# A change to a kernel

A Trainium2 kernel in raw Bass. Each change is traced through the code before it is run; then its result is given, and at the end why.

## The inputs

From the reference program:

~~~python
kernel_name = 'mk_conv_preact_d1_conv_nhwc768_r2_8650c2'
_drawn_inputs = setup_inputs
def setup_inputs(seed: int=0):
    np.random.seed(seed)
    _w = jnp.asarray
    def _rec_inputs():
        import jax
        import jax.numpy as jnp
        _gk = jax.random.key(seed)
        x = -0.0002221 + 1 * jax.random.normal(jax.random.fold_in(_gk, 1), (8, 32, 32, 384), jnp.float32)
        return x
    x = _rec_inputs()
    def _L0_conv_setup():
        import jax, jax.numpy as jnp
        import numpy as np
        DIM = 384
        NUM_BLOCKS = 4
        BLOCK = DIM // NUM_BLOCKS
        SCALE = 0.02
        def _block_mul(t, w):
            return jnp.einsum('...bd,bdk->...bk', t, w)
        key = jax.random.key(seed)
        ks = jax.random.split(key, 7)
        x = jax.random.normal(ks[0], (8, 32, 32, DIM), dtype=jnp.float32)
        w1 = SCALE * jax.random.normal(ks[1], (2, NUM_BLOCKS, BLOCK, BLOCK), dtype=jnp.float32)
        b1 = SCALE * jax.random.normal(ks[2], (2, NUM_BLOCKS, BLOCK), dtype=jnp.float32)
        w2 = SCALE * jax.random.normal(ks[3], (2, NUM_BLOCKS, BLOCK, BLOCK), dtype=jnp.float32)
        b2 = SCALE * jax.random.normal(ks[4], (2, NUM_BLOCKS, BLOCK), dtype=jnp.float32)
        lim = 1.0 / np.sqrt(DIM)
        bias_w = jax.random.uniform(ks[5], (DIM, DIM), minval=-lim, maxval=lim, dtype=jnp.float32)
        bias_b = jax.random.uniform(ks[6], (DIM,), minval=-lim, maxval=lim, dtype=jnp.float32)
        return {'x': x, 'w1': w1, 'b1': b1, 'w2': w2, 'b2': b2, 'bias_w': bias_w, 'bias_b': bias_b}
    _L0_conv_all = _L0_conv_setup()
    _L0_conv_in = {k: v for k, v in _L0_conv_all.items() if k in ('w1', 'b1', 'w2', 'b2', 'bias_w', 'bias_b')}
    del _L0_conv_all
    return {'x': x, 'L0_conv_w1': _L0_conv_in['w1'], 'L0_conv_b1': _L0_conv_in['b1'], 'L0_conv_w2': _L0_conv_in['w2'], 'L0_conv_b2': _L0_conv_in['b2'], 'L0_conv_bias_w': _L0_conv_in['bias_w'], 'L0_conv_bias_b': _L0_conv_in['bias_b']}
def setup_inputs(seed=0):
    import zlib
    import numpy as np
    out = dict(_drawn_inputs(seed))
    spreads = {}
    factors = {'L0_conv_b1': 8.0}
    for name, (base, spread) in spreads.items():
        noise = np.random.default_rng([zlib.crc32(name.encode()), seed]).standard_normal(out[name].shape)
        drawn = base * np.exp(spread * noise) if base else spread * noise
        out[name] = jnp.asarray(drawn.astype(out[name].dtype))
    for name, factor in factors.items():
        out[name] = (out[name] * factor).astype(out[name].dtype)
    return out
~~~

## The kernel

This version passes the check below. Parts that the changes do not touch are left out, as marked.

~~~python
import numpy as np
import concourse.bass as bass
from concourse import mybir
from contextlib import ExitStack
BATCHES, SIDE, CH = 8, 32, 384
BLOCKS, BC = 4, 96
GROUP = 12
TILES = 8
NT = 3
KT = NT + 1
# ... lines 11 to 16 stand in the diff
    for kind in range(2):
        for j in range(2):
            first = kind == 0 and j == 0
            for kw in range(17):
                c = np.cos(2 * np.pi * kw * w / SIDE) / ROOT
                s = -np.sin(2 * np.pi * kw * w / SIDE) / ROOT
                t = width[kind, 2 * j:2 * j + 2]
                half = np.sqrt(0.5)
# ... lines 25 to 44 left out
    height = np.zeros((SIDE, 16, 2))
    height[:, 0, 0] = 1
    height[:, 0, 1] = (-1.0) ** kh
    for q in range(1, 16):
        height[:, q, 0] = np.sqrt(2) * np.cos(2 * np.pi * kh * q / SIDE)
        height[:, q, 1] = np.sqrt(2) * np.sin(2 * np.pi * kh * q / SIDE)
    height /= ROOT
    hgt = np.zeros((2, TILES, 2, 2, 4, 4, SIDE))
    rows = height.reshape(SIDE, TILES, 2, 2)
# ... lines 54 to 59 stand in the diff
    xib = np.zeros_like(xia)
    for t in range(TILES):
        for j in range(2):
            q = 2 * t + j
            for x in range(2):
                for part in range(2):
                    xf[part, 0, t, j, x, part, x] = height[:, q, 0]
                    xia[part, x, :, part, t, j, x] = height[:, q, 0]
                    if q == 0:
                        xf[part, 1, t, j, x, part, x] = height[:, 0, 1]
                        xi[part, x, :, part, 64 + x] = height[:, 0, 1]
# ... lines 71 to 90 stand in the diff
    block3 = np.zeros((128, 128))
    for a in range(128):
        for b in range(128):
# ... lines 94 to 99 left out
H_SCALE = 32.0
Z_EVAC = 2.0 ** -7
H_EVAC = 1 / H_SCALE
G_EVAC = 2.0 ** -12
W_TOP = 8.0
TAB, TAB16 = {}, {}
TABW = TAB16W = 0
# ... lines 107 to 113 stand in the diff
    width, hgt, xf, xi, inv, const = fourier_tables()
    own, block3 = group_tables()
    tab = np.zeros((128, TABW))
    tab16 = np.zeros((128, TAB16W))
    def put(name, a):
        table, place = (tab, TAB) if name in TAB else (tab16, TAB16)
        table[:a.shape[0], place[name][0]:place[name][1]] = a.reshape(a.shape[0], -1)
# ... lines 121 to 125 left out
    inv = H_SCALE * inv.transpose(1, 0, 2)
# ... lines 127 to 136 left out
    mark_a = mark.copy()
    mark_a[1, 0, 0, 0, 15] = 1
    mark_a[2, :, :, 0, 15] = 1
    mark_a[2, 0, 0, 0, 15] = 0
# ... lines 141 to 148 stand in the diff
    return tab, np.stack([high, low], axis=1), marks.astype(np.float16)
def spectral_block_kernel(nc, x, w1, b1, b1h, w2, w2t, b2, bias_wt, bias_b, tab_d, tab16_d, marks_d, out):
    f32 = mybir.dt.float32
    f16 = mybir.dt.float16
# ... lines 153 to 155 left out
    AX = mybir.AxisListType
    ctx = ExitStack()
    with ctx:
        def sb(name, shape, dt=f32):
            return ctx.enter_context(nc.sbuf_tensor(name, shape, dt))
        def sem(name):
            return ctx.enter_context(nc.semaphore(name))
        x_sb = [sb(f"x_sb{p}", [128, TILES, CH]) for p in range(2)]
        yraw = sb("yraw", [128, NT, 2, 512])
        y = [sb(f"y{p}", [128, 2, KT, 2, 512], f16) for p in range(2)]
# ... lines 166 to 172 stand in the diff
        tab = sb("tab", [128, TABW])
        tab16 = sb("tab16", [128, 2, TAB16W], f16)
        w1R = sb("w1R", [128, 2, BLOCKS, 2, BC], f16)
        w1I = sb("w1I", [128, 2, BLOCKS, 2, BC], f16)
# ... lines 177 to 186 stand in the diff
        qv = sb("qv", [128, NT + 1])
        var = sb("var", [128, NT])
# ... lines 189 to 195 stand in the diff
        peaks2 = sb("peaks2", [128, 3])
        power = sb("power", [128, 2])
        s1 = sb("s1", [128, 1])
# ... lines 199 to 214 left out
        w2T = view(g_words, 1536, BC, BLOCKS, 2, BC + 3)
        banks = [ctx.enter_context(nc.psum_tensor(f"bank{i}", [128, 512], f32)) for i in range(8)]
        y_bank = banks[0:2]
        b_bank = banks[2:5]
        c_bank = banks[5:8]
        def rho_bank(j, more):
# ... lines 221 to 230 stand in the diff
        width_in = sem("width_in")
        consts_in = sem("consts_in")
# ... lines 233 to 256 left out
        y_raw = sem("y_raw")
        y_sq = sem("y_sq")
# ... lines 259 to 264 left out
        z_prod, zh_ready, zl_ready = sem("z_prod"), sem("zh_ready"), sem("zl_ready")
        spec_prod = sem("spec_prod")
# ... lines 267 to 280 stand in the diff
            return tab16[0:rows, :, TAB16[name][0]:TAB16[name][1]]
        width = T("width").rearrange("k (a m) -> k a m", a=2)
# ... lines 283 to 289 stand in the diff
        rowscale = T("rowscale")
        coef = T("coef")
        def w1_loads():
            for q in range(3):
                for ri in range(2):
                    yield w1raw[q:128:4, 0:3, ri, :], w1[ri, 0:3].rearrange("b (i q) n -> q i b n", q=3)[q]
# ... lines 296 to 301 left out
        def w2_loads():
# ... lines 303 to 307 left out
            for row in range(2):
                yield w2raw[BC + 1 + row:BC + 2 + row, :, 0, :], bias_b.rearrange("(o b n) -> o b n", o=1, b=BLOCKS)
            for blk in range(BLOCKS):
                yield w2T[:, blk, 0, BC:BC + 1], b2[0, blk, :].rearrange("(n o) -> n o", o=1)
        def bias_loads():
            for q in range(3):
                yield biasraw[q:128:4, :, :], bias_wt[0:288, :].rearrange("(b i q) n -> q i b n", q=3, b=3)[q]
# ... lines 315 to 339 stand in the diff
                    w2f[0:BC + 3].rearrange("k b a n -> k (b a n)"), w2scale[0:BC + 3, :])
        block = ctx.enter_context(nc.Block())
        @block.sync
        def _(sp):
            def load(b, p):
                for h in range(2):
                    sp.dma_start(x_sb[p][:, 4 * h:4 * h + 4, :].rearrange("p t c -> p (t c)"),
                                 x[b, :, h * 4 * CH:(h + 1) * 4 * CH]).then_inc(x_loaded[p][h], 16)
# ... lines 348 to 351 left out
            for dst, src in w1_loads():
                sp.dma_start(dst, src).then_inc(w1_in, 16)
            sp.dma_start(tab[:, WIDTH_COLS:TABW], tab_d[:, WIDTH_COLS:TABW]).then_inc(consts_in, 16)
            sp.wait_ge(zeroed, N_ZERO)
            with nc.allow_non_contiguous_dma(reason="one column of 96 per block"):
                for dst, src in w2_loads():
                    sp.dma_start(dst, src).then_inc(w2_in, 16)
            for dst, src in bias_loads():
                sp.dma_start(dst, src).then_inc(bias_in, 16)
            sp.dma_start(tab16[:, :, :], tab16_d).then_inc(tables_in, 16)
            for dst, src in b1_loads():
                sp.dma_start(dst, src).then_inc(b1_in, 16)
            load(1, 1)
            for dst, src in mark_loads():
                sp.dma_start(dst, src).then_inc(marks_in, 16)
# ... lines 367 to 386 left out
            for h in range(2):
                sp.wait_ge(stored[h], 16 * BATCHES + 16 * TILES // 2)
        @block.tensor
        def _(pe):
            def mm(o, lhsT, rhs, start, stop, **kw):
                return nc.tensor.matmul(o, lhsT, rhs, start=start, stop=stop, **kw)
            def p1(b, p, m, first=False):
                h, ct = m // NT, m % NT
                if m >= 2 or not first:
                    pe.wait_ge(y_raw, Y_ITEMS * b + m - 1)
                if m == 0 and not first:
                    pe.wait_ge(dve_step, NSTEP * (b - 1) + VAR_READ)
# ... lines 399 to 402 left out
                for i in range(4):
                    t = 4 * h + i
                    src = x_sb[p][:, t, 128 * ct:128 * ct + 128]
                    last = mm(y_bank[m % 2][:, 128 * i:128 * i + 128], src, width[:, 0 if t == 0 else 1, :], True, True)
                last.then_inc(y_prod, 1)
# ... lines 408 to 410 left out
            def mean(b):
                pe.wait_ge(y_raw, Y_ITEMS * (b + 1))
                pe.wait_ge(dve_step, NSTEP * b + MEANS)
                group_mean(mc, 0).then_inc(mean_prod, 1)
            def variance(b):
                pe.wait_ge(dve_step, NSTEP * b + MOMENTS)
                group_mean(qv, 8).then_inc(var_prod, 1)
            def mm3(o, S, W, start, stop, **kw):
                mm(o, S[0], W[0], start, False, **kw)
                mm(o, S[0], W[1], False, False, **kw)
                return mm(o, S[1], W[0], False, stop, **kw)
            def c1(b, p, first):
# ... lines 423 to 427 left out
                for u in range(9):
# ... lines 429 to 437 left out
                    bank = b_bank[u % 3]
                    if u < 8:
                        half, t = u // 4, u % 4
                        for k in range(2):
                            blk = 2 * half + k
# ... lines 443 to 472 stand in the diff
                pe.wait_ge(zl_ready, 9 * b + u + 1)
                rows = BC if u in SHORT_UNITS else 128
                table = xf if u == 8 else height[:, :, int(u in SHORT_UNITS), :]
                mm3(c_bank[u % 3][0:rows, 0:CH], [table[:, s, 0:rows] for s in range(2)],
                    [z[:, s, u, :] for s in range(2)], True, True).then_inc(spec_prod, 1)
            def p4(b, p, more, first):
                for j in range(10):
                    if j == 4:
                        c2_bias(b, p, 0 if more else 2, more, first)
                    if j == 3 and more:
                        pe.wait_ge(y_raw, Y_ITEMS * (b + 2))
# ... lines 484 to 488 left out
                    elif j > 4:
                        pe.wait_ge(rhoh_ready, 10 * b + j - 4)
                        pe.wait_ge(rhol_ready, 10 * b + j - 4)
# ... lines 492 to 494 left out
                    bank = rho_bank(j, more)
                    if j < 8:
                        K = BC if j in SHORT_UNITS else 128
                        for c in range(4):
                            last = mm3(bank[0:BC, 128 * c:128 * c + 128], [r[0:K, s, j, BC * c:BC * c + BC] for s in range(2)],
                                       [heightT[0:K, s, int(j in SHORT_UNITS), :] for s in range(2)], True, True)
                    else:
                        for c in range(2):
                            blk = 2 * (j - 8) + c
                            last = mm3(bank[0:BC, 132 * c:132 * c + 132], [r[:, s, 8, BC * blk:BC * blk + BC] for s in range(2)],
                                       [xi[:, s, :] for s in range(2)], True, True)
                    last.then_inc(rho_prod, 1)
# ... lines 507 to 547 stand in the diff
            def image(b, p, more=True, first=False):
                c1(b, p, first)
# ... lines 550 to 560 left out
                pe.wait_ge(rhoh_ready, 10 * b + 10)
                pe.wait_ge(rhol_ready, 10 * b + 10)
# ... lines 563 to 570 stand in the diff
                    if gi == 1 and more:
                        mean(b + 1)
                    if gi == 3 and more:
                        variance(b + 1)
                p6(b, range(EARLY, TILES))
# ... lines 576 to 582 left out
            for k in range(2):
                for blk in range(BLOCKS):
                    M = BC + 3 if k == 0 else BC
                    last = mm(c_bank[k][0:M, 96 * blk:96 * blk + 96], w2T[:, blk, k, 0:M], w2raw[0:BC, blk, 1, :], True, True)
                last.then_inc(w2_prod, 1)
# ... lines 588 to 593 left out
        def _(pool):
# ... lines 595 to 599 left out
            def all_peak(own, over_all):
                nc.gpsimd.partition_all_reduce(over_all, own, 128, bass.bass_isa.ReduceOp.max).then_inc(peak_reduced, 1)
# ... lines 602 to 618 left out
            (high, rest), src, scale = w2_parts
            do(nc.gpsimd.tensor_scalar(src, src, scale, None, ALU.mult))
            do(nc.gpsimd.tensor_copy(high, src))
            nc.gpsimd.tensor_tensor(rest, src, high, ALU.subtract).then_inc(w2_ready, 1)
        @block.scalar
        def _(act):
# ... lines 625 to 639 stand in the diff
            def y_high(b, p, ct):
                act.wait_ge(dve_step, NSTEP * b + CENTRED)
# ... lines 642 to 659 stand in the diff
                    nc.scalar.activation(z[:, 0, u, :], b_bank[u % 3][:, 0:CH], ACT.Copy, scale=Z_EVAC).then_inc(zh_ready, 1)
                r_high(b, 0)
                for m in range(8):
                    if more and m < Y_ITEMS:
                        y_copy(b + 1, m)
                    r_high(b, m + 1)
                    if first and m == 1:
# ... lines 667 to 686 stand in the diff
                g_high(b, 0, more)
                if more:
# ... lines 689 to 694 left out
                for gi in range(4, 7):
                    if more:
                        y_high(b + 1, 1 - p, gi - 4)
# ... lines 698 to 704 stand in the diff
                square(0, ct)
            std(0)
            for s in range(2):
                act.wait_ge(w1r_ready, s + 1)
                nc.scalar.activation(w1I[:, s, :, 1, :], w1R[:, s, :, 0, :], ACT.Copy).then_inc(w1i_ready, 1)
                nc.scalar.activation(w1I[:, s, :, 0, :], w1R[:, s, :, 1, :], ACT.Copy, scale=-1.0).then_inc(w1i_ready, 1)
# ... lines 711 to 718 left out
        def _(dve):
            def stat(b, k):
                dve.wait_ge(dve_step, NSTEP * b + k)
# ... lines 722 to 779 stand in the diff
                flat = "k a m -> k (a m)"
                low(y[p][:, 1, ct, :, :].rearrange(flat), yraw[:, ct, :, :].rearrange(flat), rstd[:, ct:ct + 1],
                    y[p][:, 0, ct, :, :].rearrange(flat)).then_inc(yl_ready, 1)
            def spectrum_sum(b, u):
                rows = BC if u in SHORT_UNITS else 128
                dve.wait_ge(spec_prod, 9 * b + u + 1)
                nc.vector.scalar_tensor_tensor(out=rsum[0:rows, u, :], in0=c_bank[u % 3][0:rows, 0:CH], scalar=H_EVAC,
                                               in1=b1s[0:rows, u // 4, :], op0=ALU.mult, op1=ALU.add).then_inc(spec_sum, 1)
            def r_low(b, u):
                rows = BC if u in SHORT_UNITS else 128
                dve.wait_ge(spec_sum, 9 * b + u + 1)
# ... lines 791 to 806 stand in the diff
                    dve.wait_ge(stored[t // 4], 16 * b + 16)
                nc.vector.scalar_tensor_tensor(out=o_sb[:, t, :], in0=o_bank[t % 4][:, 0:CH], scalar=unscale[:, :], in1=x_sb[p][:, t, :],
                                               op0=ALU.mult, op1=ALU.add).then_inc(o_ready, 1)
            def image(b, p, more=True, first=False):
                for u in range(9):
                    dve.wait_ge(z_prod, 9 * b + u + 1)
                    dve.wait_ge(zh_ready, 9 * b + u + 1)
                    low(z[:, 1, u, :], b_bank[u % 3][:, 0:CH], Z_EVAC, z[:, 0, u, :]).then_inc(zl_ready, 1)
# ... lines 815 to 821 left out
                for u in range(1, 9):
                    spectrum_sum(b, u)
                    r_low(b, u - 1)
                    if first and u == 3:
# ... lines 826 to 846 stand in the diff
                if more:
                    moments(b + 1)
# ... lines 849 to 859 left out
                g_low(b, 7, more)
                for t in range(EARLY, TILES):
# ... lines 862 to 871 stand in the diff
            def do(ins):
                steps[0] += 1
# ... lines 874 to 883 left out
            def first_scale():
# ... lines 885 to 889 left out
                nc.vector.tensor_tensor(extreme[:, 0:2], extreme[:, 0:2], coef[:, 0:2], ALU.mult).then_inc(peak_ready, 1)
# ... lines 891 to 895 left out
            def weight_low(dst, src, scale, ready):
                dve.wait_ge(ready, 1)
                low(dst[1], src, scale, dst[0]).then_inc(ready, 1)
            def second_forms():
# ... lines 900 to 905 left out
                nc.vector.tensor_tensor(w2f[0:BC, :, 3, :], w2raw[0:BC, :, 0, :], v_bank[0:BC], ALU.subtract).then_inc(w2_forms, 1)
                nc.vector.tensor_scalar(w2f[BC:BC + 3, :, 2, :], w2raw[BC:BC + 3, :, 1, :], rowscale[BC:BC + 3, :], None, ALU.mult).then_inc(w2_forms, 1)
            def largest_weight():
                dve.wait_ge(w2_forms, 2)
                nc.vector.tensor_reduce(extreme[0:BC + 3, 2:3], w2f[0:BC + 3, :, :, :], AX.XYZ, ALU.max, apply_absolute_value=True).then_inc(second_largest, 1)
            def largest_bias():
                dve.wait_ge(bias_in, 16 * N_BIAS)
                nc.vector.tensor_reduce(extreme[:, 3:4], biasraw[:, :, :], AX.XY, ALU.max, apply_absolute_value=True).then_inc(second_largest, 1)
            def second_scales():
# ... lines 915 to 920 left out
                nc.vector.tensor_scalar(unscale[:, :], unscale[:, :], 1 / (G_EVAC * H_SCALE), None, ALU.mult).then_inc(s2_ready, 1)
# ... lines 922 to 924 left out
            nc.vector.tensor_scalar(w1_high, w1_src, w1_scale, None, ALU.mult).then_inc(w1r_ready, 1)
# ... lines 926 to 938 left out
    return np.array([[h for q in (2 * t, 2 * t + 1) for h in ((0, SIDE // 2) if q == 0 else (q, SIDE - q))] for t in range(TILES)])
def kernel(x, L0_conv_w1, L0_conv_b1, L0_conv_w2, L0_conv_b2, L0_conv_bias_w, L0_conv_bias_b):
    import concourse.bacc as bacc
    from concourse.bass_utils import run_bass_kernel_spmd
    rows = rows_of_tiles()
# ... lines 944 to 948 left out
    tab, tab16, marks = constants()
# ... lines 950 to 962 left out
    got = run_bass_kernel_spmd(nc, [arrays], core_ids=[0]).results[0]["out_0"]
    got = got.reshape(BATCHES, 4, SIDE, TILES, CH).transpose(0, 3, 1, 2, 4)
# ... lines 965 to 969 left out
~~~

## The check

Each version is built for the chip and then run in the instruction-level simulator with its race detector on. The run must end, and the outputs must be finite and agree with the reference within bounds. A version can fail by a data race, a semaphore race, a deadlock, NaN or inf, wrong values, a read of memory that it has not written, or a refusal by the build. The simulator fills memory that was never written with NaN and refuses most reads of bytes that still belong to an earlier tile.

## Change 1, to the kernel above

~~~diff
--- before.py
+++ after.py
@@ -11,6 +11,9 @@
 PIX = SIDE * SIDE
 GN_EPS = 1e-5
 ROOT = float(np.sqrt(SIDE))
+def by_unit(a):
+    a = np.moveaxis(a, -3, -1)
+    return np.stack([a[..., 0, :, :, :], np.roll(a[..., 1, :, :, :], 1, axis=-3)], axis=-4)
 def fourier_tables():
     w = np.arange(SIDE)
     width = np.zeros((2, 4, SIDE, 2, 2, 2, 16))
@@ -54,6 +57,7 @@
     for slot in range(4):
         for kind in range(2 if slot < 3 else 1):
             hgt[kind, :, :, :, slot, slot] = rows.transpose(1, 2, 3, 0)
+    hgt = hgt.transpose(0, 4, 2, 3, 1, 5, 6)
     xf = np.zeros((2, 2, TILES, 2, 2, 2, 2, SIDE))
     xi = np.zeros((2, 2, SIDE, 2, 66))
     xia = np.zeros((2, 2, SIDE, 2, TILES, 2, 2))
@@ -71,20 +75,19 @@
                     else:
                         xf[part, 1, t, j, x, 1 - part, x] = height[:, q, 1] * (1 if part == 0 else -1)
                         xib[part, x, :, part, t, j, x] = height[:, q, 1]
-    xi[..., 0:32] = xia.reshape(2, 2, SIDE, 2, 32)
-    xi[..., 32:64] = xib.reshape(2, 2, SIDE, 2, 32)
+    xi[..., 0:32] = np.moveaxis(xib, 4, 6).reshape(2, 2, SIDE, 2, 32)
+    xi[..., 32:64] = np.moveaxis(xia, 4, 6).reshape(2, 2, SIDE, 2, 32)
+    xf = np.moveaxis(xf, 2, 4)
     back = width.copy()
     back[..., 0:15] *= 2
-    width = width.reshape(2, 128, 2, 64)
-    back = back.reshape(2, 128, 2, 64)
-    inv = np.zeros((3, 128, 128))
-    for n, (kind, odd) in enumerate(((0, 0), (1, 0), (1, 1))):
-        r, i = back[kind, :, 0].T, back[kind, :, 1].T
-        inv[n] = np.concatenate([i, r] if odd else [r, i])
     const = np.zeros((2, TILES, 2, 2))
     for t in range(TILES):
-        got = width[0 if t == 0 else 1].sum(0).reshape(2, 2, 2, 16)[..., 15]
+        got = width[0 if t == 0 else 1].reshape(128, 2, 2, 2, 16).sum(0)[..., 15]
         const[:, t] = np.where(np.abs(got) < 1e-9, 0, got)
+    width = by_unit(width.reshape(2, 128, 2, 4, 4, 4)).reshape(2, 128, 2, 64)
+    back = by_unit(back.reshape(2, 128, 2, 4, 4, 4)).reshape(2, 128, 2, 64)
+    inv = back.reshape(2, 128, 128).transpose(0, 2, 1)
+    const = np.moveaxis(const, 1, 3)
     return width, hgt.reshape(2, 128, 128), xf.reshape(128, 128), xi.reshape(128, 132), inv, const.reshape(64)
 def group_tables():
     own = np.zeros((128, 128))
@@ -107,7 +110,7 @@
 for _name, _wide in (("width", 256), ("own", 128), ("block3", 128), ("const", 64), ("rowscale", 1), ("coef", 5)):
     TAB[_name] = (TABW, TABW + _wide)
     TABW += _wide
-for _name, _wide in (("height", 256), ("xf", 128), ("xi", 132), ("heightT", 256), ("inv", 384), ("inv_low", 384)):
+for _name, _wide in (("height", 256), ("xf", 128), ("xi", 132), ("heightT", 256), ("inv", 256), ("inv_low", 256)):
     TAB16[_name] = (TAB16W, TAB16W + _wide)
     TAB16W += _wide
 def constants():
@@ -141,8 +144,9 @@
     mark_b = mark.copy()
     mark_b[0, 0, 0, :, 15] = 0
     extra = np.zeros((3, 32))
-    extra[1, 15] = 1
-    marks = np.concatenate([mark_a.reshape(3, 512), mark_b.reshape(3, 512), extra], axis=1)
+    extra[1, 12] = 1
+    units_a, units_b = (m.reshape(3, TILES, 4, 4, 4).transpose(0, 3, 4, 2, 1).reshape(3, 4, 128) for m in (mark_a, mark_b))
+    marks = np.concatenate([units_b[:, 3], units_a.reshape(3, 512), extra], axis=1)
     tab = tab.astype(np.float32)
     high = tab16.astype(np.float16)
     low = (tab16 - high).astype(np.float16)
@@ -166,7 +170,7 @@
         z = sb("z", [128, 2, 9, CH], f16)
         rsum = sb("rsum", [128, 9, CH])
         r = sb("r", [128, 2, 9, CH], f16)
-        rho = sb("rho", [128, 2, BLOCKS, 2, 2, 512], f16)
+        rho = sb("rho", [128, 2, BLOCKS, 2, 5 * 128], f16)
         rhoX = sb("rhoX", [128, 2, BLOCKS, 2, 32], f16)
         g = sb("g", [128, 2, TILES, CH], f16)
         o_sb = sb("o_sb", [128, TILES, CH])
@@ -177,10 +181,10 @@
         biasw = sb("biasw", [128, 2, 3, CH], f16)
         w2s = sb("w2s", [128, 2, BLOCKS, 4, BC], f16)
         b1s = sb("b1s", [128, 3, CH])
-        sumsq = sb("sumsq", [128, NT])
+        sumsq = sb("sumsq", [128, 2, NT])
         sX = sb("sX", [128, NT])
-        xs1 = sb("xs1", [128, NT, 64])
-        xs2 = sb("xs2", [128, NT, 64])
+        xs1 = sb("xs1", [128, NT, 2, 32])
+        xs2 = sb("xs2", [128, NT, 2, 32])
         mc = sb("mc", [128, NT + 1])
         mg = sb("mg", [128, NT])
         dev = sb("dev", [128, NT])
@@ -189,7 +193,7 @@
         std_t = sb("std_t", [128, NT])
         rstd = sb("rstd", [128, NT])
         newton = sb("newton", [128, NT])
-        junk = sb("junk", [128, 960])
+        junk = sb("junk", [128, 768])
         extreme = sb("extreme", [128, 5])
         b1small = sb("b1small", [2 * BLOCKS, BC])
         peaks1 = sb("peaks1", [128, 2])
@@ -221,10 +225,6 @@
             return (*b_bank, *(y_bank if more else c_bank[0:2]))[j % 5]
         EARLY = 3
         o_bank = [*b_bank, y_bank[1]]
-        def g_halves(gi):
-            low, high = slice(0, 64), slice(64, 128)
-            q, part = gi // 2, gi % 2
-            return (high if part else low, low, 2 * q), (low if part else high, high, 2 * q + 1)
         def g_bank(gi, more):
             return y_bank[gi] if gi < 2 and not more else c_bank[gi % 3]
         x_loaded = [[sem(f"x_loaded{p}{h}") for h in range(2)] for p in range(2)]
@@ -267,14 +267,13 @@
         spec_sum = sem("spec_sum")
         rh_ready, rl_ready = sem("rh_ready"), sem("rl_ready")
         rho_prod, rhoh_ready, rhol_ready = sem("rho_prod"), sem("rhoh_ready"), sem("rhol_ready")
-        rhoB_ready = sem("rhoB_ready")
         g_prod, gh_ready, gl_ready = sem("g_prod"), sem("gh_ready"), sem("gl_ready")
         o_prod = sem("o_prod")
         o_ready = sem("o_ready")
         SHORT_UNITS = (3, 7)
         Y_ITEMS = 2 * NT
-        MEANS, MOMENTS, VAR_READ, CENTRED = 4, 14, 15, 22
-        NSTEP = 22
+        MEANS, MOMENTS, VAR_READ, CENTRED = 4, 15, 16, 23
+        NSTEP = 23
         def T(name, rows=128):
             if name in TAB:
                 return tab[0:rows, TAB[name][0]:TAB[name][1]]
@@ -283,7 +282,7 @@
         height = T("height").rearrange("k s (a m) -> k s a m", a=2)
         heightT = T("heightT").rearrange("k s (a m) -> k s a m", a=2)
         xf, xi = T("xf"), T("xi")
-        inv, inv_low = (T(name).rearrange("k s (a m) -> k s a m", a=3) for name in ("inv", "inv_low"))
+        inv, inv_low = (T(name).rearrange("k s (a m) -> k s a m", a=2) for name in ("inv", "inv_low"))
         own = T("own")
         block3 = T("block3")
         const = T("const")
@@ -315,25 +314,31 @@
             yield biasraw[3:128:4, :, :], bias_wt[288:384, :].rearrange("(i b) n -> i b n", b=3)
         def mark_loads():
             for blk in range(BLOCKS):
-                yield rho[BC:BC + 3, 0, blk, 0, :, :].rearrange("k a m -> k (a m)"), marks_d[:, 0:1024]
-                yield rhoX[BC:BC + 3, 0, blk, 0, :], marks_d[:, 1024:1056]
+                yield rho[BC:BC + 3, 0, blk, 0, :], marks_d[:, 0:640]
+                yield rhoX[BC:BC + 3, 0, blk, 0, :], marks_d[:, 640:672]
         N_W1, N_B1, N_W2, N_BIAS, N_MARK = (len(list(loads())) for loads in (w1_loads, b1_loads, w2_loads, bias_loads, mark_loads))
         N_ZERO = 6
         WIDTH_COLS = TAB["width"][1]
-        def rho_ab(s, j):
-            half, t = j // 4, j % 4
-            return rho[0:BC, s, 2 * half:2 * half + 2, :, :, :].rearrange("k b a x m -> k (b a) x m")[:, :, 0, t:512:4]
-        def rho_blocks(s, half):
-            return rho[0:BC, s, 2 * half:2 * half + 2, :, :, :].rearrange("k b a x (c p) -> k (b a) x c p", p=16)
+        def place(part, t):
+            return (t + part) % 4
+        def rho_places(s, half):
+            return rho[0:BC, s, 2 * half:2 * half + 2, :, :].rearrange("k b a (e m) -> k (b a) e m", m=128)
+        def rho_unit(s, j):
+            return rho_places(s, j // 4)[:, :, 1 + j % 4, 0:96 if j in SHORT_UNITS else 128]
+        def rho_sums(j, bank):
+            return bank[0:BC, :].rearrange("k (c m) -> k c m", m=128)[:, :, 0:96 if j in SHORT_UNITS else 128]
+        def full_units(ct):
+            one = yraw[:, ct, 0, 0:384]
+            return bass.AP(one.tensor, one.offset, [one.ap[0], [640, 2], one.ap[1]])
         def block_columns(bank, blk):
             if blk < 3:
                 return bank[:, 128 * blk:128 * blk + 128].rearrange("p (i q) -> p i q", q=4)[:, :, 0:3]
             return bank[:, 3:CH:4].rearrange("p (q i) -> p i q", q=3)
         def rho_x(s, j, bank):
-            bs = slice(2 * (j - 8), 2 * (j - 8) + 2)
+            places = rho_places(s, j - 8)
             src = bank[0:BC, 0:264].rearrange("k (c m) -> k c m", m=66)
-            ab = rho[0:BC, s, bs, :, :, :].rearrange("k b a x m -> k (b a x m)")[:, 15:4096:16].rearrange("k (c m) -> k c m", m=64)
-            return ab, rhoX[0:BC, s, bs, :, 15:32:16].rearrange("k b a m -> k (b a) m"), src[:, :, 0:64], src[:, :, 64:66]
+            return [(places[:, :, 0, 96:128], src[:, :, 0:32]), (places[:, :, 4, 96:128], src[:, :, 32:64]),
+                    (rhoX[0:BC, s, 2 * (j - 8):2 * (j - 8) + 2, :, 12:14].rearrange("k b a m -> k (b a) m"), src[:, :, 64:66])]
         w1_parts = ([w1R[:, s, :, :, :].rearrange("k b a n -> k (b a n)") for s in range(2)], w1raw.rearrange("k b a n -> k (b a n)"), s1[:, :])
         bias_parts = ([biasw[:, s, :, :].rearrange("k b n -> k (b n)") for s in range(2)], biasraw.rearrange("k b n -> k (b n)"), sbias[:, :])
         w2_parts = ([w2s[0:BC + 3, s, :, :, :].rearrange("k b a n -> k (b a n)") for s in range(2)],
@@ -443,30 +448,32 @@
                             K = 128 if blk < 3 else BC
                             o = bank[:, 192 * k:192 * k + 192]
                             for part, w in ((0, w1R), (1, w1I)):
-                                S = [y[p][0:K, s, blk, part, t:512:4] for s in range(2)]
+                                at = 128 * place(part, t)
+                                S = [y[p][0:K, s, blk, part, at:at + 128] for s in range(2)]
                                 W = [w[0:K, s, blk, :, :].rearrange("k a n -> k (a n)") for s in range(2)]
                                 last = mm3(o, S, W, part == 0, part == 1)
                     else:
-                        for part in range(2):
-                            for blk in range(BLOCKS):
-                                K = 128 if blk < 3 else BC
-                                S = [y[p][0:K, s, blk, :, :].rearrange("k a n -> k (a n)")[:, 15:1024:16] for s in range(2)]
+                        for blk in range(BLOCKS):
+                            K = 128 if blk < 3 else BC
+                            columns = [[y[p][0:K, s, blk, of, 480 - 384 * of:512 - 384 * of] for s in range(2)] for of in range(2)]
+                            for part, of in ((0, 0), (0, 1), (1, 0), (1, 1)):
+                                at = 64 * part + 32 * of
                                 W = [w1R[0:K, s, blk, part, :] for s in range(2)]
-                                last = mm3(bank[64 * part:64 * part + 64, 96 * blk:96 * blk + 96], S, W, True, True)
+                                last = mm3(bank[at:at + 32, 96 * blk:96 * blk + 96], columns[of], W, True, True)
                     last.then_inc(z_prod, 1)
             def p3(b, u, first):
                 if first and u == 0:
                     pe.wait_ge(tables_in, 16)
                     pe.wait_ge(w2_forms, 2)
                 if u == 0:
-                    pe.wait_ge(gh_ready, 16 * b + 14)
-                    pe.wait_ge(gl_ready, 16 * b + 14)
+                    pe.wait_ge(gh_ready, 8 * b + 7)
+                    pe.wait_ge(gl_ready, 8 * b + 7)
                 elif u == 1:
-                    pe.wait_ge(gh_ready, 16 * b + 16)
-                    pe.wait_ge(gl_ready, 16 * b + 16)
+                    pe.wait_ge(gh_ready, 8 * b + 8)
+                    pe.wait_ge(gl_ready, 8 * b + 8)
                 elif u == 2:
-                    pe.wait_ge(gh_ready, 16 * b + 12)
-                    pe.wait_ge(gl_ready, 16 * b + 12)
+                    pe.wait_ge(gh_ready, 8 * b + 6)
+                    pe.wait_ge(gl_ready, 8 * b + 6)
                 else:
                     pe.wait_ge(spec_sum, 9 * b + u - 2)
                 pe.wait_ge(zh_ready, 9 * b + u + 1)
@@ -507,41 +514,40 @@
             def c2_bias(b, p, gi, more, first, cts=range(NT)):
                 if first and gi == 0:
                     pe.wait_ge(bias_ready, 2)
-                q, part = gi // 2, gi % 2
                 if gi < 2 and not more:
                     pass
                 elif gi < 3:
                     pe.wait_ge(spec_sum, 9 * b + 7 + gi)
                 else:
-                    pe.wait_ge(gh_ready, 16 * b + 16 + 2 * (gi - 2))
-                    pe.wait_ge(gl_ready, 16 * b + 16 + 2 * (gi - 2))
+                    pe.wait_ge(gh_ready, 8 * b + 8 + gi - 2)
+                    pe.wait_ge(gl_ready, 8 * b + 8 + gi - 2)
                 for ct in cts:
-                    mm3(g_bank(gi, more)[:, 0:CH], [y[p][:, s, ct, part, 128 * q:128 * q + 128] for s in range(2)],
+                    mm3(g_bank(gi, more)[:, 0:CH], [y[p][:, s, ct, :, :].rearrange("k a n -> k (a n)")[:, gi:1024:8] for s in range(2)],
                         [biasw[:, s, ct, :] for s in range(2)], ct == 0, False, skip_group_check=True)
             def c2_rho(b, gi, more, first):
                 if first and gi == 0:
                     pe.wait_ge(w2_ready, 1)
                     pe.wait_ge(marks_in, 16 * N_MARK)
-                q, part = gi // 2, gi % 2
                 bank = g_bank(gi, more)
                 for blk in range(BLOCKS):
                     columns = block_columns(bank, blk)
-                    parts = [(columns, rho[:, :, blk, ri, part, 128 * q:128 * q + 128], ri, 2 * part + ri) for ri in range(2)]
-                    if gi == 1:
-                        parts += [(columns[0:32], rhoX[:, :, blk, ri, :], ri, ri) for ri in range(2)]
-                    for o, S, ri, w in parts:
+                    for ri in range(2):
                         K = BC + 3 if ri == 0 else BC
-                        mm(o, S[0:K, 0], w2s[0:K, 0, blk, w, :], False, False, skip_group_check=True)
-                        mm(o, S[0:K, 0], w2s[0:K, 1, blk, w, :], False, False, skip_group_check=True)
-                        last = mm(o, S[0:BC, 1], w2s[0:BC, 0, blk, w, :], False, blk == BLOCKS - 1 and o is parts[-1][0], skip_group_check=True)
+                        for of, w, rows in ((0, 0, K), (0, 1, K), (1, 0, BC)):
+                            for part in range(2):
+                                at = 128 * (1 - part) + gi
+                                last = mm(columns[64 * part:64 * part + 64], rho[0:rows, of, blk, ri, at:at + 505:8],
+                                          w2s[0:rows, w, blk, 2 * part + ri, :], False, blk == BLOCKS - 1 and ri == 1 and of == 1, skip_group_check=True)
+                            if gi == 0:
+                                mm(columns[64:96], rhoX[0:rows, of, blk, ri, :], w2s[0:rows, w, blk, ri, :], False, False, skip_group_check=True)
                 last.then_inc(g_prod, 1)
             def p6(b, tiles):
                 for t in tiles:
                     if t >= 4:
                         pe.wait_ge(o_ready, 8 * b + 8 + t - 3)
-                    pe.wait_ge(gh_ready, 16 * b + 16 + 4 * (t // 2) + 4)
-                    pe.wait_ge(gl_ready, 16 * b + 16 + 4 * (t // 2) + 4)
-                    bank, table = o_bank[t % 4][:, 0:CH], 0 if t == 0 else 1 + t % 2
+                    pe.wait_ge(gh_ready, 8 * b + 8 + t + 1)
+                    pe.wait_ge(gl_ready, 8 * b + 8 + t + 1)
+                    bank, table = o_bank[t % 4][:, 0:CH], 0 if t == 0 else 1
                     mm(bank, inv[:, 0, table, :], g[:, 0, t, :], True, False)
                     mm(bank, inv[:, 1, table, :], g[:, 0, t, :], False, False)
                     mm(bank, inv_low[:, 0, table, :], g[:, 1, t, :], False, True).then_inc(o_prod, 1)
@@ -563,8 +569,6 @@
                 for gi in range(8):
                     if gi >= 3:
                         c2_bias(b, p, gi, more, first)
-                    if gi == 1:
-                        pe.wait_ge(rhoB_ready, 4 * b + 4)
                     if gi == 7:
                         p6(b, range(EARLY))
                     c2_rho(b, gi, more, first)
@@ -625,15 +629,18 @@
             def y_copy(b, m):
                 h, ct = m // NT, m % NT
                 act.wait_ge(y_prod, Y_ITEMS * b + m + 1)
-                nc.scalar.activation(yraw[:, ct, :, 256 * h:256 * h + 256].rearrange("k a (t m) -> k t a m", t=4),
-                                     y_bank[m % 2][:, :].rearrange("k (t a m) -> k t a m", t=4, a=2), ACT.Copy).then_inc(y_raw, 1)
+                nc.scalar.activation(yraw[:, ct, :, :].rearrange("k a (m t) -> k (a m) t", t=TILES)[:, :, 4 * h:4 * h + 4],
+                                     y_bank[m % 2][:, :].rearrange("k (t m) -> k m t", t=4), ACT.Copy).then_inc(y_raw, 1)
             def square(b, ct):
                 act.wait_ge(y_raw, Y_ITEMS * b + NT + ct + 1)
+                columns = yraw[:, ct, :, :].rearrange("k a m -> k (a m)")
                 if ct:
-                    act.wait_ge(y_sq, NT * b + ct)
-                nc.scalar.activation(junk[:, :].rearrange("k (a m) -> k a m", m=15),
-                                     yraw[:, ct, :, :].rearrange("k a (c m) -> k (a c) m", m=16)[:, :, 0:15],
-                                     ACT.Square, accum_out=sumsq[:, ct:ct + 1]).then_inc(y_sq, 1)
+                    act.wait_ge(y_sq, 2 * NT * b + 2 * ct)
+                nc.scalar.activation(junk[:, 0:768].rearrange("k (a m) -> k a m", m=384), full_units(ct),
+                                     ACT.Square, accum_out=sumsq[:, 0, ct:ct + 1]).then_inc(y_sq, 1)
+                act.wait_ge(y_sq, 2 * NT * b + 2 * ct + 1)
+                nc.scalar.activation(junk[:, 0:192].rearrange("k (a m) -> k a m", m=96), columns[:, 384:640].rearrange("k (a m) -> k a m", m=128)[:, :, 0:96],
+                                     ACT.Square, accum_out=sumsq[:, 1, ct:ct + 1]).then_inc(y_sq, 1)
             def std(b):
                 act.wait_ge(dve_step, NSTEP * b + VAR_READ)
                 nc.scalar.activation(std_t[:, :], var[:, :], ACT.Sqrt).then_inc(std_ready, 1)
@@ -642,18 +649,13 @@
                 nc.scalar.activation(y[p][:, 0, ct, :, :], yraw[:, ct, :, :], ACT.Copy, scale=rstd[:, ct:ct + 1]).then_inc(yh_ready, 1)
             def g_high(b, gi, more):
                 act.wait_ge(g_prod, 8 * b + gi + 1)
-                for rows, src, tile in g_halves(gi):
-                    nc.scalar.activation(g[rows, 0, tile, :], g_bank(gi, more)[src, 0:CH], ACT.Copy, scale=G_EVAC).then_inc(gh_ready, 1)
+                nc.scalar.activation(g[:, 0, gi, :], g_bank(gi, more)[:, 0:CH], ACT.Copy, scale=G_EVAC).then_inc(gh_ready, 1)
             def r_high(b, u):
                 rows = BC if u in SHORT_UNITS else 128
                 act.wait_ge(spec_sum, 9 * b + u + 1)
                 nc.scalar.activation(r[0:rows, 0, u, :], rsum[0:rows, u, :], ACT.Relu).then_inc(rh_ready, 1)
             def weight_high(dst, src, scale, ready):
                 nc.scalar.activation(dst[0], src, ACT.Copy, scale=scale).then_inc(ready, 1)
-            def copy_b(b, half):
-                act.wait_ge(rhoh_ready, 10 * b + 4 * half + 4)
-                v = rho_blocks(0, half)
-                nc.scalar.activation(v[:, :, 1, :, 0:15], v[:, :, 0, :, 0:15], ACT.Copy).then_inc(rhoB_ready, 1)
             def image(b, p, more=True, first=False):
                 for u in range(9):
                     act.wait_ge(z_prod, 9 * b + u + 1)
@@ -667,20 +669,18 @@
                         act.wait_ge(s2_ready, 1)
                         weight_high(*bias_parts, bias_ready)
                 for j in range(10):
-                    if j == 4:
-                        copy_b(b, 0)
                     act.wait_ge(rho_prod, 10 * b + j + 1)
                     bank = rho_bank(j, more)
-                    if j == 8:
-                        act.wait_ge(rhoh_ready, 10 * b + 8)
-                        act.wait_ge(rhol_ready, 10 * b + 8)
-                    if j < 8:
-                        nc.scalar.activation(rho_ab(0, j), bank[0:BC, :].rearrange("k (c m) -> k c m", m=128), ACT.Copy, scale=H_EVAC).then_inc(rhoh_ready, 1)
+                    if j in SHORT_UNITS:
+                        both = rho_places(0, j // 4)[:, :, 0:5:4, 0:96]
+                        sums = bank[0:BC, :].rearrange("k (c o m) -> k c o m", o=1, m=128)[:, :, :, 0:96].to_broadcast([BC, 4, 2, 96])
+                        nc.scalar.activation(both, sums, ACT.Copy, scale=H_EVAC).then_inc(rhoh_ready, 1)
+                    elif j < 8:
+                        nc.scalar.activation(rho_unit(0, j), rho_sums(j, bank), ACT.Copy, scale=H_EVAC).then_inc(rhoh_ready, 1)
                     else:
-                        xab, xc, src_ab, src_c = rho_x(0, j, bank)
-                        nc.scalar.activation(xc, src_c, ACT.Copy, scale=H_EVAC)
-                        nc.scalar.activation(xab, src_ab, ACT.Copy, scale=H_EVAC).then_inc(rhoh_ready, 1)
-                copy_b(b, 1)
+                        for to, of in rho_x(0, j, bank):
+                            last = nc.scalar.activation(to, of, ACT.Copy, scale=H_EVAC)
+                        last.then_inc(rhoh_ready, 1)
                 if more:
                     square(b + 1, 0)
                     square(b + 1, 1)
@@ -698,7 +698,7 @@
                     g_high(b, gi, more)
                 g_high(b, 7, more)
             act.wait_ge(zeroed, N_ZERO)
-            nc.scalar.activation(std_t[:, :], sumsq[:, :], ACT.Sqrt).then_inc(gh_ready, 16)
+            nc.scalar.activation(std_t[:, :], sumsq[:, 0, :], ACT.Sqrt).then_inc(gh_ready, 8)
             for m in range(Y_ITEMS):
                 y_copy(0, m)
             for ct in range(NT):
@@ -722,58 +722,60 @@
             def step(ins):
                 ins.then_inc(dve_step, 1)
             def xcols():
-                return yraw[:, :, :, :].rearrange("k c a m -> k c (a m)")[:, :, 15:1024:16]
-            constb = const.rearrange("k (o m) -> k o m", o=1).to_broadcast([128, NT, 64])
+                return yraw[:, :, :, :].rearrange("k c a (e m) -> k c (a e) m", m=128)[:, :, 3:5, 96:128]
+            constb = const.rearrange("k (o a m) -> k o a m", o=1, a=2).to_broadcast([128, NT, 2, 32])
             def bc(a):
-                return a[:, 0:NT].rearrange("k (c o) -> k c o", o=1).to_broadcast([128, NT, 64])
+                return a[:, 0:NT].rearrange("k (c o m) -> k c o m", o=1, m=1).to_broadcast([128, NT, 2, 32])
             def low(out, value, factor, high):
                 return nc.vector.scalar_tensor_tensor(out=out, in0=value, scalar=factor, in1=high, op0=ALU.mult, op1=ALU.subtract)
             def channel_means(b):
                 dve.wait_ge(y_raw, Y_ITEMS * (b + 1))
-                step(nc.vector.tensor_tensor(xs1[:, :, :], xcols(), constb, ALU.mult))
+                step(nc.vector.tensor_tensor(xs1[:, :, :, :], xcols(), constb, ALU.mult))
                 stat(b, 1)
-                step(nc.vector.tensor_reduce(mc[:, 0:NT], xs1[:, :, :], AX.X, ALU.add))
+                step(nc.vector.tensor_reduce(mc[:, 0:NT], xs1[:, :, :, :], AX.XY, ALU.add))
                 stat(b, 2)
                 step(nc.vector.tensor_scalar(mc[:, 0:NT], mc[:, 0:NT], 1.0 / PIX, None, ALU.mult))
                 stat(b, 3)
                 step(nc.vector.tensor_reduce(mc[:, NT:NT + 1], mc[:, 0:NT], AX.X, ALU.add))
-                step(nc.vector.tensor_tensor(xs1[:, :, :], bc(mc), constb, ALU.mult))
+                step(nc.vector.tensor_tensor(xs1[:, :, :, :], bc(mc), constb, ALU.mult))
                 stat(b, 5)
-                step(nc.vector.tensor_tensor(xs1[:, :, :], xcols(), xs1[:, :, :], ALU.subtract))
+                step(nc.vector.tensor_tensor(xs1[:, :, :, :], xcols(), xs1[:, :, :, :], ALU.subtract))
                 stat(b, 6)
-                step(nc.vector.tensor_tensor(xs2[:, :, :], xs1[:, :, :], xs1[:, :, :], ALU.mult))
+                step(nc.vector.tensor_tensor(xs2[:, :, :, :], xs1[:, :, :, :], xs1[:, :, :, :], ALU.mult))
                 stat(b, 7)
-                step(nc.vector.tensor_reduce(sX[:, :], xs2[:, :, :], AX.X, ALU.add))
+                step(nc.vector.tensor_reduce(sX[:, :], xs2[:, :, :, :], AX.XY, ALU.add))
             def moments(b):
                 stat(b, 8)
-                dve.wait_ge(y_sq, NT * (b + 1))
-                step(nc.vector.scalar_tensor_tensor(out=sX[:, :], in0=sumsq[:, :], scalar=2.0, in1=sX[:, :], op0=ALU.mult, op1=ALU.add))
+                dve.wait_ge(y_sq, 2 * NT * (b + 1))
+                step(nc.vector.scalar_tensor_tensor(out=sX[:, :], in0=sumsq[:, 0, :], scalar=2.0, in1=sX[:, :], op0=ALU.mult, op1=ALU.add))
                 dve.wait_ge(mean_prod, b + 1)
                 step(nc.vector.tensor_copy(mg[:, :], y_bank[0][:, 0:NT]))
-                stat(b, 10)
+                stat(b, 9)
+                step(nc.vector.scalar_tensor_tensor(out=sX[:, :], in0=sumsq[:, 1, :], scalar=2.0, in1=sX[:, :], op0=ALU.mult, op1=ALU.add))
+                stat(b, 11)
                 step(nc.vector.tensor_tensor(dev[:, :], mc[:, 0:NT], mg[:, :], ALU.subtract))
-                stat(b, 11)
+                stat(b, 12)
                 step(nc.vector.tensor_tensor(dev[:, :], dev[:, :], dev[:, :], ALU.mult))
-                stat(b, 12)
+                stat(b, 13)
                 step(nc.vector.scalar_tensor_tensor(out=qv[:, 0:NT], in0=sX[:, :], scalar=1.0 / PIX, in1=dev[:, :], op0=ALU.mult, op1=ALU.add))
-                stat(b, 13)
+                stat(b, 14)
                 step(nc.vector.tensor_reduce(qv[:, NT:NT + 1], qv[:, 0:NT], AX.X, ALU.add))
             def scales(b):
                 dve.wait_ge(var_prod, b + 1)
                 step(nc.vector.tensor_scalar(var[:, :], y_bank[0][:, 8:8 + NT], GN_EPS, None, ALU.add))
                 dve.wait_ge(std_ready, b + 1)
                 step(nc.vector.reciprocal(rstd[:, :], std_t[:, :]))
-                stat(b, 16)
+                stat(b, 17)
                 step(nc.vector.tensor_tensor(newton[:, :], rstd[:, :], rstd[:, :], ALU.mult))
-                stat(b, 17)
+                stat(b, 18)
                 step(nc.vector.tensor_tensor(newton[:, :], newton[:, :], var[:, :], ALU.mult))
-                stat(b, 18)
+                stat(b, 19)
                 step(nc.vector.tensor_scalar(newton[:, :], newton[:, :], -0.5, 1.5, ALU.mult, ALU.add))
-                stat(b, 19)
+                stat(b, 20)
                 step(nc.vector.scalar_tensor_tensor(out=rstd[:, :], in0=rstd[:, :], scalar=Y_SCALE, in1=newton[:, :], op0=ALU.mult, op1=ALU.mult))
-                step(nc.vector.tensor_tensor(xs1[:, :, :], bc(mg), constb, ALU.mult))
-                stat(b, 21)
-                step(nc.vector.tensor_tensor(xcols(), xcols(), xs1[:, :, :], ALU.subtract))
+                step(nc.vector.tensor_tensor(xs1[:, :, :, :], bc(mg), constb, ALU.mult))
+                stat(b, 22)
+                step(nc.vector.tensor_tensor(xcols(), xcols(), xs1[:, :, :, :], ALU.subtract))
             def y_low(b, p, ct):
                 dve.wait_ge(dve_step, NSTEP * b + CENTRED)
                 dve.wait_ge(yh_ready, NT * b + ct + 1)
@@ -791,16 +793,11 @@
                 dve.wait_ge(rh_ready, 9 * b + u + 1)
                 nc.vector.scalar_tensor_tensor(out=r[0:rows, 1, u, :], in0=rsum[0:rows, u, :], scalar=0.0, in1=r[0:rows, 0, u, :],
                                                op0=ALU.max, op1=ALU.subtract).then_inc(rl_ready, 1)
-            def copy_b(b, half):
-                dve.wait_ge(rhol_ready, 10 * b + 4 * half + 4)
-                v = rho_blocks(1, half)
-                nc.vector.tensor_copy(v[:, :, 1, :, 0:15], v[:, :, 0, :, 0:15]).then_inc(rhoB_ready, 1)
             def g_low(b, gi, more):
                 dve.wait_ge(g_prod, 8 * b + gi + 1)
-                for n, (rows, src, tile) in enumerate(g_halves(gi)):
-                    dve.wait_ge(gh_ready, 16 * b + 16 + 2 * gi + n + 1)
-                    nc.vector.scalar_tensor_tensor(out=g[rows, 1, tile, :], in0=g[rows, 0, tile, :], scalar=-1 / G_EVAC, in1=g_bank(gi, more)[src, 0:CH],
-                                                   op0=ALU.mult, op1=ALU.add).then_inc(gl_ready, 1)
+                dve.wait_ge(gh_ready, 8 * b + 8 + gi + 1)
+                nc.vector.scalar_tensor_tensor(out=g[:, 1, gi, :], in0=g[:, 0, gi, :], scalar=-1 / G_EVAC, in1=g_bank(gi, more)[:, 0:CH],
+                                               op0=ALU.mult, op1=ALU.add).then_inc(gl_ready, 1)
             def add_x(b, p, t):
                 dve.wait_ge(o_prod, 8 * b + t + 1)
                 if t % 4 == 0:
@@ -826,21 +823,19 @@
                         weight_low(*bias_parts, bias_ready)
                 r_low(b, 8)
                 for j in range(10):
-                    if j == 4:
-                        copy_b(b, 0)
                     dve.wait_ge(rho_prod, 10 * b + j + 1)
                     dve.wait_ge(rhoh_ready, 10 * b + j + 1)
                     bank = rho_bank(j, more)
                     if j < 8:
-                        low(rho_ab(1, j), bank[0:BC, :].rearrange("k (c m) -> k c m", m=128), H_EVAC, rho_ab(0, j)).then_inc(rhol_ready, 1)
+                        low(rho_unit(1, j), rho_sums(j, bank), H_EVAC, rho_unit(0, j)).then_inc(rhol_ready, 1)
+                        if j in SHORT_UNITS:
+                            dve.wait_ge(rhol_ready, 10 * b + j + 1)
+                            places = rho_places(1, j // 4)
+                            nc.vector.tensor_copy(places[:, :, 0, 0:96], places[:, :, 4, 0:96])
                     else:
-                        if j == 8:
-                            dve.wait_ge(rhol_ready, 10 * b + 8)
-                        xab, xc, src_ab, src_c = rho_x(1, j, bank)
-                        hab, hc, _, _ = rho_x(0, j, bank)
-                        low(xc, src_c, H_EVAC, hc)
-                        low(xab, src_ab, H_EVAC, hab).then_inc(rhol_ready, 1)
-                copy_b(b, 1)
+                        for (to, of), (high, _) in zip(rho_x(1, j, bank), rho_x(0, j, bank)):
+                            last = low(to, of, H_EVAC, high)
+                        last.then_inc(rhol_ready, 1)
                 if more:
                     channel_means(b + 1)
                 g_low(b, 0, more)
@@ -862,10 +857,10 @@
                     add_x(b, p, t)
             nc.vector.memset(w1raw[:, :, :, :], 0.0).then_inc(w1_zeroed, 1)
             for a in (w2T[:, :, 0, BC:BC + 3], w2raw[96:99, :, :, :], w2f[96:99, :, :, :], rhoX[0:BC, :, :, :, :],
-                      extreme[:, :], sumsq[:, :]):
+                      extreme[:, :], sumsq[:, :, :]):
                 nc.vector.memset(a, 0.0).then_inc(zeroed, 1)
             nc.vector.memset(qv[:, :], 0.0).then_inc(o_ready, 8)
-            nc.vector.memset(dev[:, :], 0.0).then_inc(gl_ready, 16)
+            nc.vector.memset(dev[:, :], 0.0).then_inc(gl_ready, 8)
             nc.vector.memset(mg[:, :], 0.0).then_inc(stored[0], 16)
             nc.vector.memset(newton[:, :], 0.0).then_inc(stored[1], 16)
             steps = [0]
~~~

### Trace

1. Hunks in order.
 - Constants: `by_unit`; `hgt`, `xf`, `xi`, `inv`, `const` and marks permuted; `inv` goes from 3 tables to 2 (384 to 256 wide); `marks` is 672 wide.
 - Buffers: `rho` [128,2,4,2,640], `sumsq` [128,2,NT], `xs1`/`xs2` [128,NT,2,32], `junk` 768.
 - `g_halves`, `rhoB_ready` and both `copy_b` go. MOMENTS, VAR_READ, CENTRED, NSTEP become 15, 16, 23, 23.
 - New views: `place`, `rho_places`, `rho_unit`, `rho_sums`, `full_units`, `rho_x`.
 - PE: c1, p3 waits, c2_bias, c2_rho, p6. ACT: y_copy, square, g_high, rho copies. DVE: statistics, g_low, rho lows and a place copy. `gh_ready`/`gl_ready` count 8 per image.

2. Column order of y. `width` per kind is (128, part, 4 jx, 4 A, 4 B). `moveaxis(-3,-1)` gives (part, A, B, jx); part 1 is rolled by 1 along A; the stack restores (2,128,2,4,4,4). Column m is 64·part+16·place+4·B+jx. `y_copy` writes `(m t)` with t innermost, `4h:4h+4`, so a place is 128 columns (B, jx, t). Shapes are [128,128,4] on both sides. Part 1 of unit A sits at place (A+1)%4, which is `place(1,t)`. c1 reads `at:at+128`: t=3, part 1 is at=0; t=0, part 0 is at=0; both in range.

3. Do the height rows agree? `transpose(0,4,2,3,1,5,6)` gives rows (slot, j, x, t), the order (B, jx, t). Kind 1 omits slot 3, hence zero rows 96:128 in the short table. Short unit 3 still has finite X rows in z, multiplied by zero; p3 emits 96 rows. The shared index 15 is A=3, B=3: place 3 columns 96:128 for part 0 (480:512) and place 0 columns 96:128 for part 1. `480 - 384*of` gives 480 and 96. It matches.

4. Unit 8 in c1 writes at 64·part+32·of, M=32: starts 0, 32, 64, 96. Each has start True. The Trainium skill's PSUM page says the first matmul clears bits only in the quadrants written, so four 32-row groups leave each other alone. `xf` moved axis 2 to 4 has rows (part, kind, j, x, t), matching part·64+of·32.

5. Statistics. `full_units` takes offset 0 and 640, 384 long: part 0 places 0–2, part 1 places 1–3 (ending at 1024). The second square takes 384:640 as two 128s, first 96 each. The union is everything except X columns. Second square writes `junk[0:192]` after `y_sq >= 2NT*b+2ct+1`; the next ct waits 2NT·b+2ct. Moments waits 2·NT·(b+1)=6(b+1), and three ct give 6. `sumsq[:,1,:]` is read only in moments, before VAR_READ, which ACT has waited for in `std(b)` before the next squares.

6. Step numbers: channel_means 1–8; moments 9 (sX), 10 (mg), `stat 9`, 11 (sX again), `stat 11`, 12 dev, 13 dev², 14 qv, 15 reduce = MOMENTS; scales 16 var = VAR_READ, 17 reciprocal, 18, 19, 20 newton, 21 rstd, 22 xs1, 23 = CENTRED = NSTEP. qv at 14 needs sX at 11 and dev at 13: `stat 13` covers both. `mg` at 10 precedes `stat 11`. No gap.

7. xcols has three free dims [3,2,32] with strides 1024, 128, 1. The Trainium skill's DVE operand page describes tensor_tensor's layout as three 3-D patterns; whether partition counts in those is not stated there, but its SBUF page carries partitions separately in a channel count, so three free dims fit. Const moved to (part, j, x, t) matches xcols' pair (place 3 of part 0, place 0 of part 1).

8. Who writes all of `rho` before c2_rho? Rows 0:96: units 0–2 fill places 1–3; the short unit fills place 4 columns 0:96 and, on ACT, place 0 too via `0:5:4`; DVE copies place 4 to 0 for the low part. `rho_x` fills 96:128 of places 0 and 4. Both s, both halves (j=3, 7, then 8, 9). Rows 96:99 come from marks, 640 columns, s=0, ri=0, which are the only ones read with K=99. `xi` 0:32 is xib for place 0, 32:64 xia for place 4: part 0 reads places 1–4, so it gets xia. Mark layout: `units_b[:,3]` then units_a; a and b differ only at index 15, in unit 3, so places 1–3 can be shared.

9. The DVE place copy carries no increment. Is it ordered before PE? It first waits `rhol_ready >= 10b+j+1`, closing its read of the preceding low. After j=7's copy, j=8 and j=9 lows increment to 10b+10, and PE waits for 10b+10. The Trainium skill's PSUM page gives VectorE's queue as strict FIFO, and its Vector page says the next op, unless it is not held, starts after the pipe empties; the copy's writes precede the later op's completion. The same holds for the non-final X pieces on ACT, though the drain wording is for DVE; ACT's queue is strict FIFO and the pieces share one pipeline, with completion of the third following the first two. The unchanged style of the check remains a residual risk.

10. Removed waits. `rhoB_ready` guarded copies that no longer exist. ACT's and DVE's j=8 waits guarded rewriting column 15; X now goes to 96:128, disjoint from 0:96. Next image's rho writes follow `rho_prod`, issued after this image's c2_rho on PE.

11. c2_rho: at=128(1−part)+gi. gi=7, part 0: 135, end 640, 64 columns. Rows are part, place, B, jx, matching c2_bias's `gi:1024:8` (128 columns) and rolled `inv`. Bias start covers 128 rows × 384 columns first. Output starts 0 and 64, and 64:96 for rhoX. rhoX columns 12:14 land on rows 76, 77: place 0, B=3, jx 0 and 1, t=0, as `64+x` and `extra[1,12]` require. gi==0 is tile 0. Weights `ri` are kept.

12. Semaphores gh/gl: start 8. p3 u=0 waits 8b+7 (gi=6, c_bank[0]), u=1 8b+8 (gi=7), u=2 8b+6 (gi=5). c2_bias gi=3 waits 8b+9, the release of gi=0. p6 t waits 8b+9+t; t=0..2 run at gi==7 after c2_bias(7) waited 8b+13, no cycle. t=3 on y_bank[1] in the last image waits 8b+12, past gi=1. g_low waits for its own high, keeping ACT and DVE off the same bank.

13. `inv` index 0 or 1 fits a=2. Lines filling `inv`, and any other `junk` use, are left out. Space shrinks: rho 32768 to 20480 bytes.

14. Nothing found fails. The riskiest access is the place-0 low copy without an increment, closed by the later `rhol_ready` increments and PE's `10 * b + 10` wait. The forecast is a pass.

Verdict before the run: it passes the check (chance of passing: 85 in 100).

### Result

The version failed with a data race.

~~~text
PsumBankConflict: PSUM bank conflict (core 0): Activation READ(bank5) and the earlier PE WRITE(bank5) both use PSUM bank 5, partitions 64-95, and nothing orders them: the earlier instruction is PE instruction #438 and engine Activation is only synchronized with PE instructions through #437.
Prior Instruction I-799 :  PE Matmult out=[dt.float32@bank5_set+32771:[[512, 32], [4, 32], [128, 3]]] in=[dt.float16@w2s_set+1248:[[3072, 96], [1, 96]], dt.float16@rhoX_set+480:[[512, 96], [1, 32]]] start_tensor_calc=False stop_tensor_calc=False tile_size=(128, 32) tile_position=(0, 64) 
Current Instruction I-4386 : ACT Activation wait:S[g_prod]>=1 out=[dt.float16@g_set:[[6144, 128], [1, 384]]] in=[dt.float32@bank5_set:[[512, 128], [1, 384]], 0, 0.000244140625, 0] func=ActivationFunctionType.Copy  update:S[gh_ready]++1
~~~

## Trying a fix

The message pairs the Activation read of all 128 partitions of bank 5 with a PE write to partitions 64-95 of that bank. The write, PE #438, reads `rhoX_set+480` and `w2s_set+1248` at tile position (0, 64): it is the extra matmul on `columns[64:96]` for `gi == 0`. `c2_rho` binds `last` only in the `part` loop, and the change issues the extra matmul after that loop. In the final pass `last` is #437, which carries `g_prod`, and #438 follows it with no increment. `g_high` waits for `g_prod` at 1, so it is ordered only through #437. The repair must put every matmul of the bank at or before the counted one. Issuing the extra matmul ahead of the `part` loop does this and also places it before the matmuls with stop set.

~~~diff
--- before.py
+++ after.py
@@ -535,10 +535,10 @@
                         K = BC + 3 if ri == 0 else BC
                         for of, w, rows in ((0, 0, K), (0, 1, K), (1, 0, BC)):
+                            if gi == 0:
+                                mm(columns[64:96], rhoX[0:rows, of, blk, ri, :], w2s[0:rows, w, blk, ri, :], False, False, skip_group_check=True)
                             for part in range(2):
                                 at = 128 * (1 - part) + gi
                                 last = mm(columns[64 * part:64 * part + 64], rho[0:rows, of, blk, ri, at:at + 505:8],
                                           w2s[0:rows, w, blk, 2 * part + ri, :], False, blk == BLOCKS - 1 and ri == 1 and of == 1, skip_group_check=True)
-                            if gi == 0:
-                                mm(columns[64:96], rhoX[0:rows, of, blk, ri, :], w2s[0:rows, w, blk, ri, :], False, False, skip_group_check=True)
                 last.then_inc(g_prod, 1)
             def p6(b, tiles):
~~~

The final matmul of every `c2_rho` call now carries `g_prod`, so both `g_high` and `g_low` are ordered after the extra writes. The terms are only added in another order; `c2_bias` has already started all 128 rows, and no count or buffer changes. The remaining risk is a second fault that this early stop hid, in the permuted tables, the marks or the uncounted place copy. The traced counts and index orders agree, so a pass is likely. Chance of passing: 85 in 100.

The patched version passed the check.

The run confirms that the race is gone and that no second fault shows under this check; the patched version was not run on a chip. The patch cures the fault: the order of issue changes, so the counted matmul is now really the last one. It adds no wait and gives up no part of the change. Binding `last` to the extra matmul where the change had put it should order it too, since it would then carry `g_prod` for `gi == 0`; that form was not run.

## Why change 1 failed

The deciding rule stands in the Trainium skill's PSUM page: an engine-attached update fires on that instruction's completion, so a matmul issued later is not covered. The skill also says that matmuls complete in program order, so counting the last one issued covers all the others.

The replaced code was safe because `last =` took every third matmul of `parts`, the `rhoX` entries included.

A chip would be exposed too: a PE write and a ScalarE read in one bank and quadrant at once raise `PSUM_COLLISION`, or the read misses the last addend (not run).

The trace in hindsight. Step 11 left out the deciding question. It checked ranges, row starts and that `rhoX` columns 12:14 land on rows 76 and 77, but never asked which matmul `last` names when `last.then_inc(g_prod, 1)` runs. The removed lines assigned `last` on the final matmul of each entry in `parts`, a difference that a comparison of the two forms would have shown. Step 12 relied on `g_prod` again, counting only `gh_ready` and `gl_ready`.

Step 9 asked the same kind of question about the DVE place copy, yet never put it to PE. Its argument is also weaker than stated: the Trainium skill's VectorE page says the drain is not a data-visibility fence. The uncounted place copy and `rho_x` pieces also stand in the patched version, so they were not the fault that this check reports.

To carry over. When a matmul group is rewritten, list the matmuls in issue order for each branch and confirm that the increment hangs on the last one issued, above all where a conditional call follows the assignment to `last`.
